# A change to a kernel

A Trainium2 kernel in raw Bass for eight cores. Each change is traced through the code before it is run; then its result is given, and at the end why.

## The inputs

From the reference program:

~~~python
kernel_name = 'mk_hybrid_d1_jaxref_r8_df8f11'
~~~

The reference program's inputs, by name, type and shape, before any split over the cores:

~~~text
L0_attn_a_x: float32 [4, 1024, 128]
L0_attn_a_w_qkv: float32 [128, 384]
L0_attn_a_w_out: float32 [128, 128]
L0_attn_a_b_out: float32 [128]
L0_attn_a_gamma: float32 [128]
L0_attn_a_beta: float32 [128]
L0_attn_b_norm_w: float32 [128]
L0_attn_b_skip_w: float32 [256, 128]
L0_attn_b_in_w: float32 [256, 128]
L0_attn_b_conv_w: float32 [256, 1, 4]
L0_attn_b_conv_b: float32 [256]
L0_attn_b_wd1: float32 [64, 256]
L0_attn_b_wd2: float32 [256, 64]
L0_attn_b_wd2_b: float32 [256]
L0_attn_b_wb: float32 [16, 256]
L0_attn_b_wc: float32 [16, 256]
L0_attn_b_A_log: float32 [256, 16]
L0_attn_b_W_D: float32 [256]
L0_attn_b_out_w: float32 [128, 256]
L0_ffn_w_router: float32 [128, 8]
L0_ffn_fc1_w: float32 [8, 128, 256]
L0_ffn_fc2_w: float32 [8, 128, 128]
L0_ffn_gate_w: float32 [128, 256]
L0_ffn_up_w: float32 [128, 256]
L0_ffn_down_w: float32 [256, 128]
~~~

## The kernel

This version passes the check below. Parts that the changes do not touch are left out, as marked.

~~~python
from contextlib import ExitStack
import concourse.bass as bass
from concourse import mybir
F32 = mybir.dt.float32
F32R = mybir.dt.float32r
BF16 = mybir.dt.bfloat16
ALU = mybir.AluOpType
ACT = mybir.ActivationFunctionType
AX_X = mybir.AxisListType.X
CORES = 8
BATCHES, S, D = 4, 1024, 128
P = 128
TB = S // P
HALF = S // 2
HALVES = S // HALF
CT = HALF // P
H, HD = 16, 8
HG = 4
GROUPS = H // HG
STRIP = P // HG
TERMS = STRIP // HD
E, TOPK, I = 8, 2, 128
NE = E + 2
PARTS = 3
ME, MN, MR, MC = 256, 16, 64, 4
# ... lines 26 to 29 left out
KERN_EPS = 1e-6
SCALE = float(HD) ** -0.5
VW = HD + 1
class Names:
    pass
class Chain:
    def __init__(self, sem):
        self.sem, self.n = sem, 0
    def did(self, ins):
        ins.then_inc(self.sem, 1)
        self.n += 1
    def wait(self, eng):
        eng.wait_ge(self.sem, self.n)
class Tokens:
    def __init__(self, nc, ctx, name):
        sb = lambda n, s: ctx.enter_context(nc.sbuf_tensor(f"{name}_{n}", s, F32))
        sem = lambda n: ctx.enter_context(nc.semaphore(f"{name}_{n}"))
        self.stats, self.moments = sb("stats", [P, TB, 6]), sb("moments", [P, TB, 2])
        self.var_eps, self.rstd = sb("var_eps", [P, TB]), sb("rstd", [P, TB])
        self.var_ready, self.rstd_ready = sem("var_ready"), sem("rstd_ready")
        self.step = Chain(sem("steps"))
    def take(self, dve, tiles, src):
        for t in tiles:
            self.step.did(dve.bn_stats(self.stats[:, t], src(t)))
        self.step.wait(dve)
        for t in tiles:
            self.step.did(dve.bn_aggr(self.moments[:, t], self.stats[:, t]))
        self.step.wait(dve)
        r = slice(tiles[0], tiles[-1] + 1)
        dve.tensor_scalar(self.var_eps[:, r], self.moments[:, r, 1], LN_EPS, None, ALU.add).then_inc(self.var_ready, 1)
    def root(self, pool, k, n, tiles):
        r = slice(tiles[0], tiles[-1] + 1)
        pool.wait_ge(self.var_ready, n + 1)
        pool.tensor_tensor(self.rstd[:, r], self.var_eps[:, r], k.minus_half[:, r], ALU.pow).then_inc(self.rstd_ready, 1)
    def norm(self, dve, t, out, src):
        return dve.tensor_scalar(out, src, self.moments[:, t, 0:1], self.rstd[:, t:t + 1], ALU.subtract, ALU.mult)
# ... lines 66 to 71 stand in the diff
ACT_EXTRA = 12
FIRST_CHUNK = dict(turn_heads=35, heads_out=37, project_heads=40, out_sum=41, out_stats=42, out_scale=43, in_stats=46,
                   in_norm=49, turn_xn=50, xn_out=51, xn_low=51, route=52, compare=52, rank=54, take=57, tanh=57,
                   shares=59, turn_parts=60, parts_out=61)
ON_DVE = "out_sum", "out_stats", "out_scale", "in_stats", "in_norm", "xn_low", "compare", "rank", "take", "shares"
HALF_SETS = {2: (True, False, True, False), 3: (True, False, True, True), 4: (True, True, True, True), 1: (False, False, True, False)}
HALVES_ON_ACT = {2: 1, 4: 3, 9: 1, 13: 3, 14: 3, 16: 3, 22: 3, 27: 3, 31: 3, 32: 3, 36: 1, 38: 3, 40: 3, 41: 3, 42: 3,
                 44: 4, 47: 4, 48: 3, 49: 3, 53: 4, 54: 3, 56: 3, 57: 3, 58: 3, 59: 3, 63: 3}
ON_ACT = [on for m in range(STEPS) for on in HALF_SETS[HALVES_ON_ACT.get(m, 2)]]
PLACE = [sum(ON_ACT[v] == ON_ACT[q] for v in range(q)) for q in range(2 * PAIRS)]
FIRST = ("k", 0, 0), ("q", 0, 0)
COMPACT = ("k", 1), ("k", 0), ("q", 0), ("q", 1)
COMPACT_AT = None, 0, 1, 9
STRIP_TERMS = {"k": ((0, 2), (1, 3)), "q": ((0, 1), (2, 3))}
# ... lines 86 to 93 stand in the diff
            tasks[m] = ("first", stage)
    return tasks
def attention(nc, k, a, ff):
    with ExitStack() as ctx:
        sb = lambda n, s, d=F32: ctx.enter_context(nc.sbuf_tensor("att_" + n, s, d))
        pb = lambda n, w: ctx.enter_context(nc.psum_tensor("att_" + n, [P, w], F32))
        sem = lambda n: ctx.enter_context(nc.semaphore("att_" + n))
        tokens = Tokens(nc, ctx, "att_in")
        w_qk = {"q": sb("w_q", [P, GROUPS, P]), "k": sb("w_k", [P, GROUPS, P])}
        w_v = sb("w_v", [P, D])
        low_rows = sb("low_rows", [P, 4])
        xn, xnT = k.xn, sb("xnT", [P, S])
        high = sb("high", [P, 2, HALF], F32R)
# ... lines 107 to 116 stand in the diff
        weights_loaded, rows_loaded = sem("weights_loaded"), sem("rows_loaded")
        xn_ready, xn_turned, xnT_ready = sem("xn_ready"), sem("xn_turned"), sem("xnT_ready")
        projected, high_ready, first_split = sem("projected"), sem("high_ready"), sem("first_split")
        strips_loaded = [sem(f"strips_loaded{n}") for n in range(len(SPREAD_SETS))]
        v_projected, v_ready = sem("v_projected"), sem("v_ready")
        scored, act_relu, dve_relu, valued = sem("scored"), sem("act_relu"), sem("dve_relu"), sem("valued")
        o_copied, o_turned, o_steps, o_done = sem("o_copied"), sem("o_turned"), sem("o_steps"), sem("o_done")
        block = ctx.enter_context(nc.Block())
        ff.psX = ff.psY = psM
        halves = [slice(h * HALF, (h + 1) * HALF) for h in range(HALVES)]
        tiles = [list(range(h * CT, (h + 1) * CT)) for h in range(HALVES)]
        tasks = misc_tasks()
        weights_total, rows_total = 3 * 16, HG * TERMS * 16
        first_place = scores[1][:, 0:HALF], scores[1][:, HALF:]
        low_of = {"k": 0, "q": 1}
        v_place = (psO[:, :], scores[2][:, 0:HALF])
        def wait_relu(eng, q):
            eng.wait_ge(act_relu if ON_ACT[q] else dve_relu, PLACE[q] + 1)
        def wait_split(eng, which, g, half):
            if (which, g, half) in FIRST:
                eng.wait_ge(first_split, FIRST.index((which, g, half)) + 1)
            else:
                spread = [(COMPACT.index((which, half)), g) in spreads for spreads in SPREAD_SETS].index(True)
                eng.wait_ge(strips_loaded[spread], len(SPREAD_SETS[spread]) * TERMS * 16)
        @block.sync
        def _(sp):
            for h in range(HALVES):
                src = a["x"][halves[h]].rearrange("(t p) d -> p t d", p=P)
                sp.dma_start(k.x[:, tiles[h][0]:tiles[h][-1] + 1], src).then_inc(k.x_loaded[h], 16)
            for j in range(HG):
                for term in range(TERMS):
                    rows = a["low_rows"][j * STRIP + term * HD:j * STRIP + (term + 1) * HD]
                    sp.dma_start(low_rows[j * STRIP + term:(j + 1) * STRIP:TERMS], rows).then_inc(rows_loaded, 16)
            sp.wait_ge(weights_loaded, weights_total)
            def spread_strips(n, g, spread):
                which, half = COMPACT[n]
                heads = slice(g * STRIP, (g + 1) * STRIP)
                for part, ready in enumerate((high_ready, first_split)):
                    sp.wait_ge(ready, len(FIRST) + n + 1)
                    for term in STRIP_TERMS[which][part]:
                        sp.dma_start(qk[which][term::TERMS, g, halves[half]].bitcast(F32),
                                     two_terms[heads, n, part].bitcast(F32)).then_inc(strips_loaded[spread], 16)
            for spread, spreads in enumerate(SPREAD_SETS):
                if spread == len(SPREAD_SETS) - 1:
                    for dst, name in ((k.b_out, "b_out"), (k.gamma, "gamma"), (k.beta, "beta"), (k.before, "before")):
                        sp.dma_start(dst[:, :], a[name].broadcast_to([P, a[name].shape[1]])).then_inc(k.consts_loaded, 16)
                    k.load_ffn_weights(sp)
                for n, g in spreads:
                    spread_strips(n, g, spread)
# ... lines 166 to 172 stand in the diff
            tokens.root(pool, k, 1, tiles[1])
            def split_weight(n):
                wide, (w_high, w_low) = k.ffn_split[n]
                pool.tensor_copy(w_high, wide).then_inc(k.w_high_ready, 1)
                pool.wait_ge(k.w_high_ready, n + 1)
                pool.tensor_tensor(w_low, wide, w_high.bitcast(F32), ALU.subtract).then_inc(k.w_low_ready, 1)
            def spread_parts():
                pool.wait_ge(k.ident_loaded, 16)
                pool.tensor_copy(k.ident_b[:, :], k.ident[:, :]).then_inc(k.spread_ready, 1)
                pool.wait_ge(k.consts_loaded, k.consts_total)
                pool.tensor_copy(k.spread[:, :, :], k.part_rows[:, :].unsqueeze(2).broadcast_to([P, E, P])).then_inc(k.spread_ready, 1)
            pool.wait_ge(weights_loaded, weights_total)
            for which in "kq":
                once = w_qk[which][:, :, :].rearrange("p g (j r) -> p g j r", j=HG)[:, :, :, 0:HD]
                pool.tensor_copy(w_heads[which][:, :].rearrange("p (g j r) -> p g j r", g=GROUPS, j=HG), once).then_inc(ones_set, 1)
            pool.wait_ge(k.consts_loaded, k.consts_total)
            pool.wait_ge(xn_turned, HALVES)
            over = lambda v: v[:, :].unsqueeze(1).broadcast_to([P, TB, D])
            pool.tensor_tensor(k.xn[:, :, :], xn[:, :, :], over(k.b_out), ALU.add).then_inc(k.xn_kept, 1)
            pool.tensor_tensor(k.x[:, :, :], k.x[:, :, :], over(k.beta), ALU.add).then_inc(k.beta_added, 1)
            spread_parts()
            pool.wait_ge(k.ffn_weights_loaded, k.ffn_weights_total)
            for piece in range(len(k.ffn_split)):
                split_weight(piece)
            pool.wait_ge(k.ssm_weights_loaded, k.ssm_weights_total)
            for t in range(MC):
                pool.tensor_tensor(k.conv_w[:, t], k.in_w[:, :], k.conv_w[:, t], ALU.mult).then_inc(k.made_ready, 1)
            pool.tensor_tensor(k.w_d_diag[:, :, :], k.ident[:, :].unsqueeze(1).broadcast_to([P, MT, P]),
                               k.w_d[:, :].unsqueeze(2).broadcast_to([P, MT, P]), ALU.mult).then_inc(k.w_d_ready, 1)
            pool.wait_ge(k.exp_a, 1)
            pool.tensor_scalar(k.neg_a[:, :, :], k.neg_a[:, :, :], -1.0, 1.0, ALU.mult, ALU.mult).then_inc(k.neg_a_ready, 1)
            ff.zero_parts(pool)
            for stage in ff.pool_stages:
                ff.pool_stages[stage](pool, 0)
        @block.scalar
        def _(act):
            act.dma_start(k.ident[:, :], a["ident"]).then_inc(k.ident_loaded, 16)
            act.dma_start(k.minus_half[:, :], a["minus_half"]).then_inc(k.half_loaded, 16)
# ... lines 211 to 219 stand in the diff
                act.wait_ge(scored, q + 1)
                if u >= W_RING:
# ... lines 222 to 228 stand in the diff
            for h in range(HALVES):
                act.wait_ge(xn_turned, h + 1)
                act.copy(xnT[:, halves[h]], scores[0][:, halves[h]]).then_inc(xnT_ready, 1)
            def compact_high(n):
                act.wait_ge(projected, len(FIRST) + n + 1)
                act.copy(two_terms[:, n, 0], psM[:, :]).then_inc(high_ready, 1)
            for n in range(len(FIRST)):
                act.wait_ge(projected, n + 1)
                act.copy(high[:, n], first_place[n]).then_inc(high_ready, 1)
            compact_high(0)
            v_out(0)
            v_out(1)
            for m in range(STEPS + 1):
# ... lines 242 to 249 stand in the diff
                kind, *what = tasks.get(m - 1, ("",))
                if kind == "compact":
                    compact_high(COMPACT.index(tuple(what)))
                for stage in ff.act_stages:
                    if FIRST_CHUNK[stage] == m:
                        ff.act_stages[stage](act, 0)
                if m == STEPS - 3:
                    act.preload_act_table_set("silu_and_others")
        @block.vector
        def _(dve):
            dve.memset(k.low[LOW:LOW + 1, :], 1.0).then_inc(k.zeroed, 1)
            x_tile = lambda t: k.x[:, t]
            def norm(h):
                dve.wait_ge(tokens.rstd_ready, h + 1)
                for t in tiles[h]:
                    tokens.norm(dve, t, xn[:, t], k.x[:, t]).then_inc(xn_ready, 1)
            for h in range(HALVES):
                dve.wait_ge(k.x_loaded[h], 16)
                tokens.take(dve, tiles[h], x_tile)
            norm(0)
            norm(1)
            dve.wait_ge(weights_loaded, weights_total)
            for which, g, _ in FIRST:
                terms = w_qk[which][:, g].rearrange("p (j t c) -> p j c t", j=HG, t=TERMS)
                dve.tensor_copy(w_first[which][:, :].rearrange("p (j c t) -> p j c t", j=HG, t=TERMS), terms).then_inc(xn_ready, 1)
            dve.wait_ge(rows_loaded, rows_total)
            def split(n):
                which, g, half = FIRST[n]
                low = 2 + low_of[which]
                dve.wait_ge(high_ready, n + 1)
                dve.scalar_tensor_tensor(out=qk[which][:, g, halves[half]], in0=high[:, n].bitcast(F32),
                                         scalar=low_rows[:, low:low + 1], in1=first_place[n],
                                         op0=ALU.mult, op1=ALU.add).then_inc(first_split, 1)
            def compact_low(n):
                dve.wait_ge(high_ready, len(FIRST) + n + 1)
                dve.tensor_tensor(two_terms[:, n, 1], psM[:, :], two_terms[:, n, 0].bitcast(F32), ALU.subtract).then_inc(first_split, 1)
            for n in range(len(FIRST)):
                split(n)
            compact_low(0)
            def relu(q):
                u, j = divmod(q, 2)
                dve.wait_ge(scored, q + 1)
                if u >= W_RING:
                    dve.wait_ge(valued, (u - W_RING) // 2 + 1)
                dve.tensor_scalar(w[:, u % W_RING, j], scores[u % RING][:, halves[j]], SCALE, 0.0,
                                  ALU.mult, ALU.max).then_inc(dve_relu, 1)
            step = Chain(o_steps)
# ... lines 297 to 310 stand in the diff
                        relu(q)
                kind, *what = tasks.get(m - 1, ("",))
                if kind == "turn":
                    normalise(*what)
                if kind == "compact":
                    compact_low(COMPACT.index(tuple(what)))
# ... lines 317 to 336 stand in the diff
            pe.wait_ge(k.ident_loaded, 16)
            for h in range(HALVES):
                pe.wait_ge(xn_ready, (h + 1) * CT)
                for t in tiles[h]:
                    mm = pe.transpose(scores[0][:, t * P:(t + 1) * P], xn[:, t], k.ident[:, :])
                mm.then_inc(xn_turned, 1)
            pe.wait_ge(weights_loaded, weights_total)
            for n, (which, g, half) in enumerate(FIRST):
                pe.wait_ge(xnT_ready, half + 1)
                project(which, g, half, first_place[n]).then_inc(projected, 1)
            pe.wait_ge(xnT_ready, HALVES)
            project_heads(*COMPACT[0]).then_inc(projected, 1)
            for h in range(HALVES):
                project_v(h)
            def score(m):
                half, g, kt = m // (GROUPS * TB), m // TB % GROUPS, m % TB
                wait_split(pe, "q", g, half)
                wait_split(pe, "k", g, kt // CT)
                for pair in range(2):
                    u = 2 * m + pair
                    if u == 0:
                        pe.wait_ge(xnT_ready, HALVES)
                    elif u == 1:
                        pe.wait_ge(first_split, len(FIRST))
                    elif u < RING:
                        pe.wait_ge(v_ready, HALVES)
                    for j in range(2):
                        if u >= RING:
                            wait_relu(pe, 2 * (u - RING) + j)
                        r = slice((2 * pair + j) * STRIP, (2 * pair + j + 1) * STRIP)
                        pe.matmul(scores[u % RING][:, halves[j]], qk["k"][r, g, kt * P:(kt + 1) * P],
# ... lines 368 to 381 stand in the diff
                for t in range(CT):
                    mm = pe.transpose(psM[:, t * P:(t + 1) * P], oT[:, b % 2, t * P:(t + 1) * P], k.ident[:, :])
                mm.then_inc(o_turned, 1)
            release = {"turn_heads": (ff.headsT_ready, 1), "project_heads": (ff.y_taken, 1), "turn_xn": (ff.xn_low_ready, 1),
                       "route": (ff.logit_taken, 1), "turn_parts": (ff.partsT_ready, 1)}
            score(0)
            free, turned = (first_split, len(FIRST) + 1), 0
            for m in range(STEPS):
                if m + 1 < STEPS:
                    score(m + 1)
                if m in tasks:
                    pe.wait_ge(*free)
                    kind, *which = tasks[m]
                    if kind == "compact":
                        project_heads(*which).then_inc(projected, 1)
                        free = first_split, len(FIRST) + COMPACT.index(tuple(which)) + 1
# ... lines 398 to 404 stand in the diff
                        ff.pe_stages[which[0]](pe, 0)
# ... lines 406 to 412 stand in the diff
RING_H = 3
NEXT = dict(turn_heads=-1, heads_out=-1, project_heads=-1, out_sum=0, out_stats=0, out_scale=0, out_root=0, add_normed=1,
            in_stats=2, in_root=2, in_norm=3, turn_xn=3, xn_out=4, xn_low=4, route=4, compare=5, rank=6, take=7,
            tanh=8, shares=8, turn_parts=8, parts_out=9)
class Experts:
    def __init__(self, nc, k, ctx, name, first_tile, chunks, after_attention):
        sb = lambda n, s, d=F32: ctx.enter_context(nc.sbuf_tensor(name + "_" + n, s, d))
        sem = lambda n: ctx.enter_context(nc.semaphore(name + "_" + n))
        self.nc, self.k, self.name, self.first_tile, self.chunks, self.after_attention = nc, k, name, first_tile, chunks, after_attention
        self.in_tokens = Tokens(nc, ctx, name + "_in")
        self.xn = sb("xn", [P, CT, D])
        self.xnT = [sb("xnT_" + n, [P, chunks, HALF], F32R) for n in ("high", "low")]
        self.logit, self.rank, self.taken, self.taken_logit = (sb(n, [P, CT, E]) for n in ("logit", "rank", "taken", "taken_logit"))
        self.above, self.equal = sb("above", [P, CT, E, E]), sb("equal", [P, CT, E, E])
        self.logit_sum = sb("logit_sum", [P, CT])
        self.margin, self.half_tanh, self.share, self.rest = (sb(n, [P, CT, E]) for n in ("margin", "half_tanh", "share", "rest"))
        self.parts, self.partsT = sb("parts", [P, CT, P], BF16), sb("partsT", [P, chunks, HALF], BF16)
        self.parts_zeroed, self.step = sem("parts_zeroed"), Chain(sem("steps"))
        self.xn_ready, self.xn_turned, self.xnT_ready, self.xn_low_ready = sem("xn_ready"), sem("xn_turned"), sem("xnT_ready"), sem("xn_low_ready")
        self.routed, self.logit_taken, self.margin_ready, self.tanh_ready = sem("routed"), sem("logit_taken"), sem("margin_ready"), sem("tanh_ready")
        self.parts_ready, self.parts_turned, self.partsT_ready = sem("parts_ready"), sem("parts_turned"), sem("partsT_ready")
        self.pe_stages = {"turn_xn": self.turn_xn, "route": self.route, "turn_parts": self.turn_parts}
        self.act_stages = {"xn_out": self.xn_out, "tanh": self.tanh, "parts_out": self.parts_out}
        self.dve_stages = {"in_stats": self.in_stats, "in_norm": self.in_norm, "xn_low": self.xn_low, "compare": self.compare,
                           "rank": self.rank_experts, "take": self.take_experts, "shares": self.split_shares}
        self.pool_stages = {"in_root": self.in_root}
        if after_attention:
            self.out_tokens = Tokens(nc, ctx, name + "_out")
            self.headsT, self.y, self.yn = sb("headsT", [P, HALF]), sb("y", [P, CT, D]), sb("yn", [P, CT, D])
            self.heads_turned, self.headsT_ready, self.heads_projected = sem("heads_turned"), sem("headsT_ready"), sem("heads_projected")
# ... lines 443 to 457 left out
    def add_normed(self, pool, c):
# ... lines 459 to 461 left out
        for j, t in enumerate(self.tiles(c)):
            pool.tensor_scalar(yn[:, j], yn[:, j], self.out_tokens.rstd[:, t:t + 1], 1.0, ALU.mult, ALU.mult).then_inc(self.yn_ready, 1)
        pool.wait_ge(self.yn_ready, (c + 1) * CT)
        pool.wait_ge(self.k.beta_added, 1)
        pool.tensor_tensor(x, x, yn[:, :, :], ALU.add).then_inc(self.x_added, 1)
# ... lines 467 to 478 left out
    def out_sum(self, dve, c):
        dve.wait_ge(self.k.xn_kept, 1)
        dve.wait_ge(self.heads_projected, c + 1)
        dve.tensor_tensor(self.y[:, :, :], self.psY[:, :].rearrange("p (t d) -> p t d", d=D), self.chunk(self.k.xn, c), ALU.add).then_inc(self.y_taken, 1)
# ... lines 483 to 485 left out
    def out_scale(self, dve, c):
# ... lines 487 to 489 left out
        for j, t in enumerate(self.tiles(c)):
            dve.scalar_tensor_tensor(out=self.yn[:, j], in0=self.y[:, j], scalar=self.out_tokens.moments[:, t, 0:1], in1=self.k.gamma[:, :],
                                     op0=ALU.subtract, op1=ALU.mult).then_inc(self.scaled_ready, 1)
# ... lines 493 to 505 left out
    def compare(self, dve, c):
# ... lines 507 to 509 left out
        of = self.logit[:, :, :].unsqueeze(3).broadcast_to([P, CT, E, E])
        other = self.logit[:, :, :].unsqueeze(2).broadcast_to([P, CT, E, E])
        self.step.did(dve.tensor_tensor(self.above[:, :, :, :], other, of, ALU.is_gt))
        self.step.did(dve.tensor_tensor(self.equal[:, :, :, :], other, of, ALU.is_equal))
    def rank_experts(self, dve, c):
        above, equal, step = self.above[:, :, :, :], self.equal[:, :, :, :], self.step
        before = self.k.before[:, :].rearrange("p (a b) -> p a b", a=E).unsqueeze(1).broadcast_to([P, CT, E, E])
        dve.wait_ge(self.k.consts_loaded, self.k.consts_total)
        step.wait(dve)
        step.did(dve.tensor_tensor(equal, equal, before, ALU.mult))
        step.wait(dve)
        step.did(dve.tensor_tensor(above, above, equal, ALU.add))
        step.wait(dve)
        step.did(dve.tensor_reduce(self.rank[:, :, :], above, AX_X, ALU.add))
    def take_experts(self, dve, c):
        step = self.step
        step.wait(dve)
        step.did(dve.tensor_scalar(self.taken[:, :, :], self.rank[:, :, :], TOPK - 0.5, None, ALU.is_lt))
        step.wait(dve)
        step.did(dve.tensor_tensor(self.taken_logit[:, :, :], self.logit[:, :, :], self.taken[:, :, :], ALU.mult))
        step.wait(dve)
        step.did(dve.tensor_reduce(self.logit_sum[:, :], self.taken_logit[:, :, :], AX_X, ALU.add))
        step.wait(dve)
        dve.scalar_tensor_tensor(out=self.margin[:, :, :], in0=self.logit_sum[:, :].unsqueeze(2).broadcast_to([P, CT, E]),
                                 scalar=-0.5, in1=self.logit[:, :, :], op0=ALU.mult, op1=ALU.add).then_inc(self.margin_ready, 1)
    def split_shares(self, dve, c):
        step, share, rest, parts = self.step, self.share[:, :, :], self.rest[:, :, :], self.parts
        dve.wait_ge(self.parts_zeroed, 1)
        dve.wait_ge(self.tanh_ready, c + 1)
        step.did(dve.tensor_scalar(share, self.half_tanh[:, :, :], 0.5, 0.5, ALU.mult, ALU.add))
        step.wait(dve)
        step.did(dve.tensor_tensor(share, share, self.taken[:, :, :], ALU.mult))
# ... lines 542 to 544 left out
        step.did(dve.tensor_copy(parts[:, :, 0:E], share))
        step.wait(dve)
        step.did(dve.tensor_tensor(rest, share, parts[:, :, 0:E], ALU.subtract))
        step.wait(dve)
        step.did(dve.tensor_copy(parts[:, :, E:2 * E], rest))
# ... lines 550 to 555 left out
    def turn_heads(self, pe, c):
        if c:
            pe.wait_ge(self.partsT_ready, c)
        for j, t in enumerate(self.tiles(c)):
            mm = pe.transpose(self.psX[:, j * P:(j + 1) * P], self.k.heads[:, t], self.k.ident[:, :])
# ... lines 561 to 595 left out
    def run(self, first_done, out=None, beside=None):
        nc, k, chunks, after_attention = self.nc, self.k, self.chunks, self.after_attention
        with ExitStack() as ctx:
            sb = lambda n, s, d=F32: ctx.enter_context(nc.sbuf_tensor(self.name + "_" + n, s, d))
            pb = lambda n: ctx.enter_context(nc.psum_tensor(self.name + "_" + n, [P, HALF], F32))
            sem = lambda n: ctx.enter_context(nc.semaphore(self.name + "_" + n))
# ... lines 602 to 605 left out
            psC, psO = pb("psC"), pb("psO")
# ... lines 607 to 610 left out
            o_copied, o_turned, o_added = sem("o_copied"), sem("o_turned"), sem("o_added")
# ... lines 612 to 635 left out
            def ahead(c, s, by):
                n = c * NE + s + by
                return divmod(n, NE) if n < chunks * NE else None
# ... lines 639 to 675 left out
            def _(act):
# ... lines 677 to 690 left out
                def body(c, s):
# ... lines 692 to 696 left out
                    if s == NE - 1:
# ... lines 698 to 700 left out
                        for cols, _ in parts_of(c, s):
                            act.copy(oT[:, cols], psO[:, cols]).then_inc(o_copied, 1)
# ... lines 703 to 714 left out
            def _(dve):
                def hide(c, s):
                    n = c * NE + s
                    for cols, more in parts_of(c, s):
                        dve.wait_ge(silu_ready, n + 1 + more)
                        if s >= SHARED:
                            m = c * E + s - SHARED
                            dve.wait_ge(c_ready, m + 1)
                            dve.tensor_tensor(silu[:, s % 2, cols], silu[:, s % 2, cols], psC[:, cols], ALU.mult).then_inc(shared_out, 1)
# ... lines 724 to 727 left out
                        dve.tensor_tensor(hidden[:, n % RING_H, cols], silu[:, s % 2, cols], psG[s % 2][:, cols], ALU.mult).then_inc(hidden_ready, 1)
                def body(c, s):
# ... lines 730 to 733 left out
                    if s == NE - 1:
                        if LAST_LOW_ON_DVE and c == chunks - 1:
                            low_out(dve, c, s)
                        for cols, more in parts_of(c, s):
                            x = self.chunk(k.x, c)[:, cols.start // P:cols.stop // P]
                            dve.wait_ge(o_turned, c + 1 + more)
                            dve.tensor_tensor(x, x, out_place(c, more)[:, cols].rearrange("p (t d) -> p t d", d=D), ALU.add).then_inc(o_added, 1)
# ... lines 741 to 755 left out
            def _(pe):
                pe.wait_ge(k.w_low_ready, len(k.ffn_split))
                pe.wait_ge(k.spread_ready, 2)
                def up(c, s):
# ... lines 760 to 763 left out
                    x = [half[:, c] for half in self.xnT]
# ... lines 765 to 773 left out
                def down(c, s):
                    n, e = c * NE + s, ORDER[s]
                    if s == 0 and c:
                        pe.wait_ge(o_copied, c)
                    for cols, more in parts_of(c, s):
                        pe.wait_ge(high_ready, n + 1 + more)
                        pe.matmul(psO[:, cols], w2[0][:, e], hidden_high[:, n % RING_H, cols], start=(s == 0), stop=False)
                        pe.matmul(psO[:, cols], w2[1][:, e], hidden_high[:, n % RING_H, cols], start=False, stop=False)
                        pe.wait_ge(*low_signal(c, s, more))
                        pe.matmul(psO[:, cols], w2[0][:, e], hidden_low[:, n % RING_H, cols], start=False, stop=(s == NE - 1 and cols.stop == HALF)).then_inc(down_done, 1)
                def turn_out(c):
# ... lines 785 to 787 left out
                    for cols, more in parts_of(c, NE - 1):
                        pe.wait_ge(o_copied, c + 1 + more)
# ... lines 790 to 824 left out
PAD = 4
# ... lines 826 to 848 left out
AT_DECAY = dict(normalise=2, xT_out=3, channels_out=16, low_out=17, magnitude=20, soften=21, columns=26, dx_out=33)
SPREAD_AT = ("first", "first", "turn", "convolve", "lower")
CONVOLVE_AT = 1, 3, 5, 7
AT_UNIT = dict(make_delta=11, feed_own=14, store=10, residual=21)
class StateSpace:
    BESIDE = dict(take=0, root=1, normalise=1, turn=2, xT_out=3, convolve0=3, convolve1=4,
                  channels0=5, channels1=5, lower=5, low_out=6, raise_z=6, magnitude=7, soften=8, make_delta=8, suffix=9)
    def __init__(self, nc, k, ctx, experts):
        sb = lambda n, s, d=F32: ctx.enter_context(nc.sbuf_tensor("ssm_" + n, s, d))
        sem = lambda n: ctx.enter_context(nc.semaphore("ssm_" + n))
        self.nc, self.k, self.experts = nc, k, experts
        self.stats, self.moments = sb("stats", [P, TB, 6]), sb("moments", [P, TB, 2])
        self.squares, self.roots, self.neg_mean = sb("squares", [P, 2, TB]), sb("roots", [P, 2, TB]), sb("neg_mean", [P, TB])
        self.shift = sb("shift", [P, TB])
# ... lines 863 to 866 left out
        self.step = Chain(sem("steps"))
        self.squares_ready, self.roots_ready, self.xr_ready = sem("squares_ready"), sem("roots_ready"), sem("xr_ready")
        self.turned, self.xT_ready, self.halo_ready = sem("turned"), sem("xT_ready"), sem("halo_ready")
# ... lines 870 to 879 left out
    def take(self, dve, h):
        step, r, var = self.step, self.rows[h], self.moments[:, self.rows[h], 1]
        for t in self.tiles[h]:
            step.did(dve.bn_stats(self.stats[:, t], self.k.x[:, t]))
        step.wait(dve)
        for t in self.tiles[h]:
            step.did(dve.bn_aggr(self.moments[:, t], self.stats[:, t]))
        step.wait(dve)
        dve.tensor_scalar(self.squares[:, 0, r], var, LN_EPS, None, ALU.add).then_inc(self.squares_ready, 1)
        dve.tensor_scalar(self.squares[:, 1, r], var, 1.0 + LN_EPS, LN_EPS * LN_EPS, ALU.mult, ALU.add).then_inc(self.squares_ready, 1)
        dve.tensor_scalar(self.neg_mean[:, r], self.moments[:, r, 0], -1.0, None, ALU.mult).then_inc(self.squares_ready, 1)
    def root(self, pool, h):
        r = self.rows[h]
        pool.wait_ge(self.squares_ready, 3 * (h + 1))
        half = self.k.minus_half[:, :].rearrange("p (a t) -> p a t", a=2)
        pool.tensor_tensor(self.roots[:, :, r], self.squares[:, :, r], half, ALU.pow).then_inc(self.roots_ready, 1)
    def normalise_own(self, act, h):
        act.wait_ge(self.roots_ready, HALVES + 1)
        act.wait_ge(self.turned, h)
# ... lines 899 to 901 left out
    def scaled(self, pool, out, t, root):
        return pool.tensor_scalar(out, self.k.x[:, t], self.neg_mean[:, t:t + 1], self.roots[:, root, t:t + 1], ALU.add, ALU.mult)
    def normalise(self, pool, h):
        pool.wait_ge(self.roots_ready, h + 1)
        if h:
            pool.wait_ge(self.turned, h)
        for j, t in enumerate(self.tiles[h]):
            self.scaled(pool, self.xr[:, j], t, 1).then_inc(self.xr_ready, 1)
    def turn(self, pe, h, psT):
        pe.wait_ge(self.xr_ready, (h + 1) * CT)
        for j in range(CT):
            mm = pe.transpose(psT[:, j * P:(j + 1) * P], self.xr[:, j], self.k.ident[:, :])
        mm.then_inc(self.turned, 1)
    def xT_out(self, act, h, psT):
        act.wait_ge(self.turned, h + 1)
        act.mul(self.xT[:, h, PAD:], psT[:, :], self.k.norm_w[:, 0:1]).then_inc(self.xT_ready, 1)
    def convolve(self, pe, h, e, psC):
# ... lines 919 to 921 left out
        for t in range(MC):
            first = PAD + 1 - MC + t
            mm = pe.matmul(psC[:, :], self.k.conv_w[:, t, e * P:(e + 1) * P], self.xT[:, h, first:first + HALF], start=(t == 0), stop=(t == MC - 1))
        mm.then_inc(self.conv_done, 1)
    def convolve_tap(self, pe, h, t, psC):
# ... lines 927 to 929 left out
        first = PAD + 1 - MC + t
        for e in range(MT):
            mm = pe.matmul(psC[e][:, :], self.k.conv_w[:, t, e * P:(e + 1) * P], self.xT[:, h, first:first + HALF], start=(t == 0), stop=(t == MC - 1))
# ... lines 933 to 949 left out
    def load_b(self, sp, i):
        h, n = UNITS[i]
        row = FEED_PLACE[i] % ROWS
        sp.dma_start(self.b_all[:, row], self.k.bc_rows[n:n + 1, self.halves[h]].broadcast_to([P, HALF])).then_inc(self.b_loaded[row], 16)
# ... lines 954 to 969 left out
    def make_delta(self, dve, h, psZ):
        dve.wait_ge(self.soft_ready, (h + 1) * SOFT_STEPS)
        for e in range(MT):
            dve.scalar_tensor_tensor(out=self.delta[:, e, self.halves[h]], in0=psZ[e][:, :], scalar=0.0, in1=self.soft[:, e],
                                     op0=ALU.max, op1=ALU.add).then_inc(self.delta_ready, 1)
    def add_up(self, dve):
        first = self.halves[0]
        dve.wait_ge(self.suffix_set, 1 + MT)
        for e in range(MT):
            dve.wait_ge(self.delta_ready, e + 1)
            later = self.delta[:, e, first]
            dve.tensor_tensor_scan(self.suffix[:, e, HALF - 2::-1], self.one[:, 0:1].broadcast_to([P, HALF - 1]), later[:, HALF - 1:0:-1],
                                   0.0, ALU.mult, ALU.add).then_inc(self.suffix_ready, 1)
            dve.scalar_tensor_tensor(out=self.dx[:, e, first], in0=self.delta[:, e, first], scalar=self.k.keep[:, 0:1],
                                     in1=self.xs[:, e, first], op0=ALU.mult, op1=ALU.mult).then_inc(self.dx_ready, 1)
    def feed_on_pool(self, pool, i):
# ... lines 986 to 988 left out
        b = self.b_all[:, place % ROWS].unsqueeze(1).broadcast_to([P, MT, HALF])
        pool.tensor_tensor(self.feed[:, i % SSM_RING], self.dx[:, :, cols], b, ALU.mult).then_inc(self.pool_feed, 1)
    def feed_own(self, dve):
        cols = self.halves[HALVES - 1]
        for e in range(MT):
            dve.wait_ge(self.delta_ready, (HALVES - 1) * MT + e + 1)
            dve.tensor_tensor(self.dx[:, e, cols], self.delta[:, e, cols], self.xs[:, e, cols], ALU.mult).then_inc(self.dx_ready, 1)
    def at(self, eng, name, s):
# ... lines 997 to 1011 left out
        if name == "pool":
            if "root" in here:
                self.root(eng, 0)
            if "normalise" in here:
                self.normalise(eng, 0)
        if name == "pe":
            if "turn" in here:
                eng.wait_ge(ff.partsT_ready, ff.chunks)
                self.turn(eng, 0, psX)
# ... lines 1021 to 1048 left out
    def run(self):
        nc, k, xs, xT, halves = self.nc, self.k, self.xs, self.xT, self.halves
        delta, dx, feed, suffix = self.delta, self.dx, self.feed, self.suffix
        with ExitStack() as ctx:
            sb = lambda n, s, d=F32: ctx.enter_context(nc.sbuf_tensor("ssm_" + n, s, d))
            pb = lambda n: ctx.enter_context(nc.psum_tensor("ssm_" + n, [P, HALF], F32))
            sem = lambda n: ctx.enter_context(nc.semaphore("ssm_" + n))
# ... lines 1056 to 1094 left out
            def feed_on_dve(dve, i):
# ... lines 1096 to 1101 left out
                b = bank[:, :].unsqueeze(1).broadcast_to([P, MT, HALF])
                dve.tensor_tensor(feed[:, i % SSM_RING], dx[:, :, halves[h]], b, ALU.mult).then_inc(dve_feed, 1)
# ... lines 1104 to 1107 left out
            def multiply_out(pool, n):
# ... lines 1109 to 1113 left out
                c = c_all[:, n % ROWS].unsqueeze(1).broadcast_to([P, MT, HALF])
                pool.tensor_tensor(part_place(n), state[:, OWN_AT[n] % SSM_RING], c, ALU.mult).then_inc(pool_out, 1)
            @block.sync
            def _(sp):
# ... lines 1118 to 1120 left out
                def load_c(n):
                    if n >= ROWS:
                        wait_out(sp, n - ROWS)
                    sp.dma_start(c_all[:, n % ROWS], k.bc_rows[MN + n:MN + n + 1, halves[own]].broadcast_to([P, HALF])).then_inc(c_loaded[n % ROWS], 16)
# ... lines 1125 to 1135 left out
            def _(pool):
# ... lines 1137 to 1139 left out
                pool.tensor_tensor(self.shift[:, r], self.neg_mean[:, r], self.roots[:, 1, r], ALU.mult).then_inc(self.roots_ready, 1)
                def residual():
# ... lines 1142 to 1145 left out
                    pool.tensor_tensor(own_x, own_x, resid[:, :, :], ALU.add).then_inc(resid_added, 1)
# ... lines 1147 to 1156 left out
            def _(act):
                def decay(j):
                    i, e = divmod(j, MT)
# ... lines 1160 to 1180 left out
                for j in range(len(UNITS) * MT):
                    if j == AT_DECAY["normalise"]:
# ... lines 1183 to 1212 left out
            def _(dve):
# ... lines 1214 to 1216 left out
                def shrink(i):
                    n = UNITS[i][1]
                    for e in range(MT):
                        j = i * MT + e
                        dve.wait_ge(decay_ready, j + 1)
                        dve.scalar_tensor_tensor(out=feed[:, i % SSM_RING, e], in0=decay_place(i, e)[0], scalar=1.0, in1=feed[:, i % SSM_RING, e],
                                                 op0=ALU.mult, op1=ALU.mult, accum_out=carry[:, n, e:e + 1]).then_inc(walked, 1)
                def scan(i):
                    n = UNITS[i][1]
                    for e in range(MT):
# ... lines 1227 to 1234 left out
                        dve.tensor_tensor_scan(state[:, i % SSM_RING, e], decay_place(i, e)[0], made, carry[:, n, e:e + 1], ALU.mult, ALU.add).then_inc(walked, 1)
                        if not OUT_ON_POOL[n]:
                            dve.wait_ge(walked, j + 1)
                            dve.wait_ge(c_loaded[n % ROWS], (n // ROWS + 1) * 16)
                            dve.tensor_tensor(part_place(n)[:, e], state[:, i % SSM_RING, e], c_all[:, n % ROWS], ALU.mult).then_inc(dve_out, 1)
                self.take(dve, own)
                dve.wait_ge(self.xT_ready, 1)
                dve.tensor_scalar(xT[:, own, 0:PAD], xT[:, 0, HALF:], k.keep[:, 0:1], None, ALU.mult).then_inc(self.halo_ready, 1)
# ... lines 1243 to 1257 left out
                for e in range(MT):
                    dve.wait_ge(gate_ready, e + 1)
                    dve.wait_ge(y_summed, e + 1)
                    dve.tensor_tensor(y[:, e], psY[e][:, :], gate[:, e], ALU.mult).then_inc(y_ready, 1)
                dve.wait_ge(resid_added, 1)
                for e in range(MT):
# ... lines 1264 to 1266 left out
                    dve.tensor_tensor(own_x, own_x, psOut[e][:, :].rearrange("p (t d) -> p t d", d=D), ALU.add).then_inc(out_added, 1)
            @block.tensor
            def _(pe):
                def spread_row(row, h, out):
                    pe.matmul(out[:, :], k.ident[0:LOW, row:row + 1].broadcast_to([LOW, P]), k.low[0:LOW, halves[h]],
# ... lines 1272 to 1308 left out
                early_spreads("first")
                for _ in range(WARM_OWN):
                    pe.matmul(psX[1][:, :], k.ident_b[:, :], k.spread[:, 0:HALF // P], start=True, stop=True)
                early_spreads("turn")
                self.turn(pe, own, psT)
# ... lines 1314 to 1362 left out
def build_program(nc, a, out):
    with ExitStack() as ctx:
        sb = lambda n, s, d=F32: ctx.enter_context(nc.sbuf_tensor(n, s, d))
        sem = lambda n: ctx.enter_context(nc.semaphore(n))
        k = Names()
        k.x, k.xn, k.heads = (sb(n, [P, TB, D]) for n in ("x", "xn", "heads"))
# ... lines 1369 to 1371 left out
        k.minus_half = sb("minus_half", [P, TB])
        k.before = sb("before", [P, E * E])
# ... lines 1374 to 1393 left out
        def load_weights(early):
# ... lines 1395 to 1410 left out
            def load_ssm_weights(sp):
                tiles = lambda name: a[name].rearrange("(t p) c -> p t c", p=P)
                sp.wait_ge(k.zeroed, 2)
                for dst, src in ((k.norm_w[:, :], a["norm_w"]), (k.skip_w[:, :], a["skip_w"]), (k.in_w[:, :], a["in_w"]),
                                 (k.conv_w[:, :, :], a["conv_w"].unsqueeze(0).broadcast_to([P, MC, ME])),
# ... lines 1416 to 1431 left out
def layout(inp):
    import numpy as np
    g = {n.replace("L0_attn_a_", "a_").replace("L0_attn_b_", "b_").replace("L0_ffn_", "f_"): np.asarray(v) for n, v in inp.items()}
    qkv = g["a_w_qkv"].reshape(D, H, 3, HD)
    strips = lambda w: np.tile(w[:, :, None, :], (1, 1, TERMS, 1)).reshape(D, GROUPS, P)
# ... lines 1437 to 1446 left out
    term = np.arange(P) % STRIP // HD
# ... lines 1448 to 1452 left out
    r["minus_half"] = np.full((P, TB), -0.5, np.float32)
    return {n: np.ascontiguousarray(v) for n, v in r.items()}
def own_inputs(x, c):
    import numpy as np
    first = c % HALVES == 0
    halves = x[c // HALVES].reshape(HALVES, HALF, D)
    return {
        "x": np.ascontiguousarray(halves[::-1] if first else halves).reshape(S, D),
        "keep": np.full((P, 1), 0.0 if first else 1.0, np.float32),
# ... lines 1462 to 1474 left out
~~~

## The check

Each version is built for the chip and then run in the instruction-level simulator with its race detector on. The run must end, and the outputs must be finite and agree with the reference within bounds. A version can fail by a data race, a semaphore race, a deadlock, NaN or inf, wrong values, a read of memory that it has not written, or a refusal by the build. The simulator fills memory that was never written with NaN and refuses most reads of bytes that still belong to an earlier tile. The race detector takes semaphore waits and drains, with what follows from them, as order. Queue order serves between TensorE's matmuls and transposes, except in the row-tile case below; on another engine it does not order a compute instruction's write after an earlier compute instruction's read, whatever the distance. It also counts as data races, when nothing orders them, two engines on one PSUM bank and 32-partition quadrant, reads included; two matmuls from different row tiles of one tiling mode into one bank and quadrant; and two Pool instructions in which different Q7 cores both read or both write the same 16 partitions, the cores being counted from each operand's start partition. A wait on an engine's compute instruction covers its earlier compute instructions. Most reads of SBUF or PSUM bytes last written under another tensor's name are refused, padding included.

## Change 1, to the kernel above

~~~diff
--- before.py
+++ after.py
@@ -66,6 +66,7 @@
 STEPS = HALVES * GROUPS * TB
 PAIRS = 2 * STEPS
 BLOCKS = HALVES * GROUPS
+BANKED = BLOCKS // 2
 RING = 3
 WARM_START = 8
 W_RING = 6
@@ -86,8 +87,8 @@
 SPREAD_SETS = ((0, 0),), ((0, 1), (1, 1), (2, 1)), ((1, 2), (2, 2), (0, 2)), ((1, 3), (2, 3), (0, 3)), ((3, 0), (3, 1), (3, 2), (3, 3))
 def misc_tasks():
     tasks = {m: ("compact", which, half) for (which, half), m in zip(COMPACT, COMPACT_AT) if m is not None}
-    for b in range(BLOCKS - 1):
-        tasks[(b + 1) * TB + (1 if b + 1 == GROUPS else 6)] = ("turn", b)
+    for b in range(BANKED - 1):
+        tasks[(b + 1) * 2 * TB + (1 if (b + 1) * 2 == GROUPS else 6)] = ("turn", b)
     for stage, m in FIRST_CHUNK.items():
         if stage in ("turn_heads", "project_heads", "turn_xn", "route", "turn_parts"):
             assert m not in tasks
@@ -107,10 +108,10 @@
         two_terms = sb("two_terms", [P, len(COMPACT), 2, HALF], F32R)
         w_heads, w_first = ({which: sb(f"w_{part}_{which}", [P, P]) for which in "qk"} for part in ("heads", "first"))
         qk = {"q": sb("q", [P, GROUPS, S], F32R), "k": sb("k", [P, GROUPS, S], F32R)}
-        v_in = sb("v_in", [P, TB, H * VW + STRIP - VW])
+        v_in = sb("v_in", [P, TB, (2 * H - 1) * VW + STRIP])
         w = sb("w", [P, W_RING, 2, HALF])
         oT = sb("oT", [P, 2, HALF])
-        den, inv_den = sb("den", [P, CT, HG]), sb("inv_den", [P, CT, HG])
+        den, inv_den = sb("den", [P, CT, HG, 2]), sb("inv_den", [P, CT, HG, 2])
         scores = [pb(f"scores{j}", 2 * HALF) for j in range(RING)]
         psO, psM = pb("psO", HALF), pb("psM", HALF)
         ones_set = sem("ones_set")
@@ -166,7 +167,10 @@
             k.load_ssm_weights(sp)
         @block.gpsimd
         def _(pool):
-            pool.memset(v_in[:, :, :], 1.0).then_inc(ones_set, 1)
+            pool.memset(v_in[:, :, :], 0.0).then_inc(ones_set, 1)
+            pool.wait_ge(ones_set, 1)
+            own_columns = v_in[:, :, 0:2 * H * VW].rearrange("p t (h c) -> p t h c", c=2 * VW)
+            pool.memset(own_columns[:, :, :, HD:VW], 1.0).then_inc(ones_set, 1)
             pool.memset(k.wd2[:, :], 0.0).then_inc(k.zeroed, 1)
             pool.wait_ge(k.half_loaded, 16)
             tokens.root(pool, k, 0, tiles[0])
@@ -211,9 +215,9 @@
             for dst, name in ((w_qk["k"][:, :, :], "w_k"), (w_qk["q"][:, :, :], "w_q"), (w_v[:, :], "w_v")):
                 act.dma_start(dst, a[name]).then_inc(weights_loaded, 16)
             def v_out(h):
-                act.wait_ge(ones_set, 1)
+                act.wait_ge(ones_set, 2)
                 act.wait_ge(v_projected, h + 1)
-                out = v_in[:, h * CT:(h + 1) * CT, 0:H * VW].rearrange("p t (h c) -> p t h c", c=VW)[:, :, :, 0:HD]
+                out = v_in[:, h * CT:(h + 1) * CT, 0:2 * H * VW].rearrange("p t (h c) -> p t h c", c=2 * VW)[:, :, :, 0:HD]
                 act.copy(out, v_place[h].rearrange("p (t h d) -> p t h d", t=CT, d=HD)).then_inc(v_ready, 1)
             def relu(q):
                 u, j = divmod(q, 2)
@@ -222,7 +226,7 @@
                     act.wait_ge(valued, (u - W_RING) // 2 + 1)
                 act.activation(w[:, u % W_RING, j], scores[u % RING][:, halves[j]], ACT.Relu, scale=SCALE).then_inc(act_relu, 1)
             def o_out(b):
-                act.wait_ge(valued, (b + 1) * TB)
+                act.wait_ge(valued, (b + 1) * 2 * TB)
                 if b >= 2:
                     act.wait_ge(o_turned, b - 1)
                 act.copy(oT[:, b % 2], psO[:, :]).then_inc(o_copied, 1)
@@ -242,8 +246,8 @@
                 for q in range(4 * m, 4 * m + 4):
                     if q < 2 * PAIRS and ON_ACT[q]:
                         relu(q)
-                if m and m % TB == 0:
-                    o_out(m // TB - 1)
+                if m and m % (2 * TB) == 0:
+                    o_out(m // (2 * TB) - 1)
                 if m == STEPS // 2 + 4:
                     act.wait_ge(k.ssm_weights_loaded, k.ssm_weights_total)
                     act.activation(k.neg_a[:, :, :], k.a_log[:, :, :], ACT.Exp).then_inc(k.exp_a, 1)
@@ -297,14 +301,15 @@
             def normalise(b):
                 t = psM[:, :].rearrange("p (t h c) -> p t h c", t=CT, h=HG)
                 dve.wait_ge(o_turned, b + 1)
-                step.did(dve.tensor_scalar(den[:, :, :], t[:, :, :, HD], KERN_EPS, None, ALU.add))
+                step.did(dve.tensor_scalar(den[:, :, :, :], t[:, :, :, HD:2 * VW:VW], KERN_EPS, None, ALU.add))
                 step.wait(dve)
-                step.did(dve.reciprocal(inv_den[:, :, :], den[:, :, :]))
+                step.did(dve.reciprocal(inv_den[:, :, :, :], den[:, :, :, :]))
                 step.wait(dve)
-                half, g = b // GROUPS, b % GROUPS
-                out = k.heads[:, half * CT:(half + 1) * CT, g * HG * HD:(g + 1) * HG * HD].rearrange("p t (h d) -> p t h d", d=HD)
-                dve.tensor_tensor(out, t[:, :, :, 0:HD], inv_den[:, :, :].unsqueeze(3).broadcast_to([P, CT, HG, HD]),
-                                  ALU.mult).then_inc(o_done, 1)
+                for odd in range(2):
+                    half, g = divmod(2 * b + odd, GROUPS)
+                    out = k.heads[:, half * CT:(half + 1) * CT, g * HG * HD:(g + 1) * HG * HD].rearrange("p t (h d) -> p t h d", d=HD)
+                    dve.tensor_tensor(out, t[:, :, :, odd * VW:odd * VW + HD], inv_den[:, :, :, odd].unsqueeze(3).broadcast_to([P, CT, HG, HD]),
+                                      ALU.mult).then_inc(o_done, 1)
             for m in range(STEPS + 1):
                 for q in range(4 * m, 4 * m + 4):
                     if q < 2 * PAIRS and not ON_ACT[q]:
@@ -317,20 +322,20 @@
                 for stage in ff.dve_stages:
                     if FIRST_CHUNK[stage] == m:
                         ff.dve_stages[stage](dve, 0)
-            normalise(BLOCKS - 1)
+            normalise(BANKED - 1)
         @block.tensor
         def _(pe):
             def project(which, g, half, out):
                 pe.wait_ge(xn_ready, TB + 1 + [at[0] for at in FIRST].index(which))
                 return pe.matmul(out, w_first[which][:, :], xnT[:, halves[half]], start=True, stop=True)
             def project_heads(which, half):
-                pe.wait_ge(ones_set, 3)
+                pe.wait_ge(ones_set, 4)
                 return pe.matmul(psM[:, :], w_heads[which][:, :], xnT[:, halves[half]], start=True, stop=True)
             def project_v(h):
                 for j in range(CT):
                     mm = pe.matmul(v_place[h][:, j * P:(j + 1) * P], xnT[:, (h * CT + j) * P:(h * CT + j + 1) * P], w_v[:, :], start=True, stop=True)
                 mm.then_inc(v_projected, 1)
-            pe.wait_ge(ones_set, 1)
+            pe.wait_ge(ones_set, 2)
             ones = v_in[:, 0:CT, 0:P]
             for _ in range(WARM_START):
                 pe.matmul(psO[:, :], ones[:, 0], ones, start=True, stop=True)
@@ -368,14 +373,15 @@
                                   qk["q"][r, g, halves[half]], start=True, stop=True).then_inc(scored, 1)
             def values(m):
                 g, kt, b = m // TB % GROUPS, m % TB, m // TB
-                if kt == 0:
+                if kt == 0 and g % 2 == 0:
                     pe.wait_ge(v_ready, HALVES)
                     if b:
-                        pe.wait_ge(o_copied, b)
+                        pe.wait_ge(o_copied, b // 2)
                 for j in range(HG):
                     wait_relu(pe, 4 * m + j)
-                    mm = pe.matmul(psO[j * STRIP:(j + 1) * STRIP, :], v_in[:, kt, (g * HG + j) * VW:(g * HG + j) * VW + STRIP], w[:, (2 * m + j // 2) % W_RING, j % 2],
-                                   start=(kt == 0), stop=(kt == TB - 1))
+                    first = (2 * (g * HG + j) - g % 2) * VW
+                    mm = pe.matmul(psO[j * STRIP:(j + 1) * STRIP, :], v_in[:, kt, first:first + STRIP], w[:, (2 * m + j // 2) % W_RING, j % 2],
+                                   start=(kt == 0 and g % 2 == 0), stop=(kt == TB - 1 and g % 2 == 1))
                 mm.then_inc(valued, 1)
             def turn(b):
                 pe.wait_ge(o_copied, b + 1)
@@ -398,7 +404,7 @@
                     elif kind == "turn":
                         turn(*which)
                         turned += 1
-                        free = o_done, turned
+                        free = o_done, 2 * turned
                     else:
                         if which[0] == "turn_heads":
                             pe.wait_ge(o_done, GROUPS)
@@ -406,7 +412,7 @@
                         free = release[which[0]]
                 values(m)
             pe.wait_ge(*free)
-            turn(BLOCKS - 1)
+            turn(BANKED - 1)
 ORDER = tuple(range(E, NE)) + tuple(range(E))
 SHARED = NE - E
 WARM, WARM_LOW = 18, 7
~~~

### Trace

1. The diff, in order:
   - `BANKED = BLOCKS // 2` = 4.
   - `misc_tasks` has three turns instead of seven.
   - `v_in` row becomes 31·9+32 = 311 floats (was 167); `den`, `inv_den` gain a last dim of 2.
   - Pool sets `v_in` to 0.0, waits on itself, then sets 1.0 in selected columns (`ones_set` 1, 2).
   - `v_out` waits 2 and writes with head pitch 18.
   - `o_out` waits `(b+1)*16` on `valued` and runs every 16 steps.
   - `normalise` makes two `o_done` increments; the last call is `BANKED - 1`.
   - `project_heads` waits `ones_set` 4; warm-up waits 2.
   - `values` changes the `o_copied` wait, stationary slice, `start` and `stop`.
   - `free` becomes `o_done, 2*turned`; the last turn is 3.

2. Who writes `v_in`? `own_columns` covers 0..287 as 16 heads × 18; `[HD:VW]` is offset 8. Head h holds V at 18h..18h+7, 1.0 at 18h+8, zeros at 18h+9..18h+17. Columns 288..310 stay zero. The second memset overlaps the first, and `pool.wait_ge(ones_set, 1)` stands between them. ACT writes V after `ones_set` 2, so both memsets are finished. Both Pool operands start at partition 0, so cores keep their own partitions.

3. Does any other wait on `ones_set` carry an old count? Increments are memset 1, memset 2, then the two `w_heads` copies 3 and 4, all on Pool. `project_heads` waits 4, `v_out` 2, warm-up 2. The counts agree. Warm-up reads columns 0..127 of `v_in`; ACT overwrites them only after `v_projected`, which comes from later PE instructions, and matmuls complete in order. Closed.

4. Stationary slice, `first = (2h - g%2)*9`, 32 columns.
   - g=0, j=0: first 0; output rows 0..7 V0, row 8 its sum, rows 9..17 zero contribution, rows 18..26 head 1, rows 27..31 zero.
   - g=1, j=0 (h=4): first 63; columns 63..71 are the zero tail of head 3, so rows 0..8 receive zero; rows 9..16 receive V4 and row 17 the sum.
   - g=3, j=3 (h=15): first 29·9 = 261, end 293 ≤ 311. Columns 288..292 are memset zeros.

   Rows 18 and up hold finite leftovers from other heads. They reach psM but no heads output reads them.

5. Does the accumulation survive across two groups? For g even, kt=0, `start` clears the bank on the strip's quadrant only; each j has its own 32-partition strip. At g odd, kt=0, `start` is false and the bits are set, so the matmul adds. The Trainium skill's PSUM page says groups in different quadrants are independent, and that bits stay until the next `first_mm`. No other matmul writes psO between: scores use other tensors, and tasks use psM. `stop` comes at kt=7 with g odd. Rows 0..8 get zero times finite w in the odd group, and rows 9..17 likewise in the even group; w is written before each read by `wait_relu`.

6. `o_copied` reuse. Block b=2 (m=16) waits 1, b=4 waits 2, b=6 waits 3. ACT runs `o_out` at m=16, 32, 48, 64 with `valued` 16, 32, 48, 64. `valued` gains one per m, so at m=16 ACT waits for `values(15)`. PE then stands at `values(16)`, waiting for `o_copied` 1. ACT's earlier relus at m=16 need `scored` from `score(16)`, issued during m=15, so there is no cycle. At m=48 the first relu's ring wait is (96-6)//2+1 = 46, already met. The last `o_out(3)` runs because the range is STEPS+1. Could a psO write meet ACT's read? The even-g wait prevents it; odd g needs none, since the copy has not started before `valued` reaches the pair's total.

7. `oT[:, b%2]`: `o_out(2)` waits `o_turned` 1, `o_out(3)` waits 2. Turns 0 and 1 are at m=22 and 33. Closed by those waits.

8. Tasks: b=0 gives 16+6 = 22; b=1 gives 32+1 = 33; b=2 gives 48+6 = 54. FIRST_CHUNK PE stages are 35, 40, 50, 52, 60, so the assertion holds. `turn(1)` at 33 needs `o_copied` 2, made at ACT m=32 after `values(31)`. It also waits `free` = `o_done` 2, made by `normalise(0)` at DVE m=23. `normalise(1)` at DVE m=34 needs scores of m=34, issued at PE m=33 before the turn. It brings `o_done` to 4. PE at 35 waits 4 through `free`, and again in `pe.wait_ge(o_done, GROUPS)`. All four groups of half 0 are then in `k.heads`.

9. Later: `turn(2)` at 54 waits `logit_taken` from route; then `free` = `o_done` 6, made at DVE m=55, awaited at m=60. After the loop `free` is `partsT_ready`, then `turn(3)` and `normalise(3)` give half 1, groups 2 and 3. The b → (half, g) map is 0:(0,0),(0,1); 1:(0,2),(0,3); 2:(1,0),(1,1); 3:(1,2),(1,3). It matches m//8.

10. `normalise` operands. `t[..., HD:2*VW:VW]` is 8:18:9, indices 8 and 17, the two denominators. Output reads are c = 0..7 and 9..16. Patterns have partition plus three free dims, as `out` had. One tensor input is PSUM, the other SBUF. Could `inv_den` be rewritten while the second multiply of the previous call reads it? The next write follows `o_turned` b+2, whose turn follows a PE wait for both increments: 2 before turn 1, 4 before `turn_heads` and turn 2, 6 at m=60 before turn 3. The same waits protect psM. If `free` had stayed at `turned`, this would have been open; `2 * turned` closes it.

11. Space: `v_in` grows 8·144·4 = 4608 bytes per partition, and the two small tensors 64 each, 4736 in all. The printed attention tensors come to about 102 KB; the FFN and state-space weights are allocated in left-out lines, so the total cannot be formed.

12. Weighing: no count, slice or slot disagrees. The riskiest new access is the odd group's unflagged accumulation into psO beside rows of the even group; the zero columns set before `ones_set` 2 and the even-only `start` close it. The next is `inv_den` reuse, closed by `free = o_done, 2 * turned`. What remains is unseen SBUF room. The forecast is a pass.

Verdict before the run: it passes the check (chance of passing: 90 in 100).

### Result

The version passed the check.

## Why change 1 passed

A near version failed with a data race:

~~~text
RaceCondition: Single-core race (core 0)
WRITE(att_v_in) without proper synchronization with prior op READ(att_v_in) which is PE instruction #8, but this WRITE is only synchronized with PE instructions through #0.
Prior Instruction I-1220 :  PE Matmult out=[dt.float32@att_psO_set:[[512, 128], [1, 512]]] in=[dt.float32@att_v_in_set:[[2488, 128], [311, 4], [1, 128]], dt.float32@att_v_in_set:[[2488, 128], [1, 128]]] start_tensor_calc=True stop_tensor_calc=True tile_size=(128, 128) tile_position=(0, 0) 
Current Instruction I-186 :  PL Memset wait:S[att_ones_set]>=1 out=[dt.float32@att_v_in_set+8:[[2488, 128], [311, 8], [18, 16]]] mode=Const constant=1065353216  update:S[att_ones_set]++1
~~~

From that version to this one:

~~~diff
--- before.py
+++ after.py
@@ -336,5 +336,5 @@
                     mm = pe.matmul(v_place[h][:, j * P:(j + 1) * P], xnT[:, (h * CT + j) * P:(h * CT + j + 1) * P], w_v[:, :], start=True, stop=True)
                 mm.then_inc(v_projected, 1)
-            pe.wait_ge(ones_set, 1)
+            pe.wait_ge(ones_set, 2)
             ones = v_in[:, 0:CT, 0:P]
             for _ in range(WARM_START):
~~~

Setting up `v_in` now takes two Pool memsets: 0.0 over everything, then 1.0 through `own_columns[:, :, :, HD:VW]`. Each adds 1 to `ones_set`. The easiest place to break is the PE warm-up, whose matmuls read columns 0..127 of `v_in` tiles 0..3. The second memset writes columns 8, 26, ..., 116 inside that range. Here `pe.wait_ge(ones_set, 2)` stands before `ones = v_in[:, 0:CT, 0:P]`, so both memsets are finished before the first read.

The near version waits for 1. PE may then start its reads when the zero memset ends, while Pool's `wait_ge(ones_set, 1)` opens at the same count and nothing makes Pool wait for PE. The message names this pair: PE instruction #8 reading `att_v_in` into `att_psO`, and I-186, the Memset at offset 8 with pattern `[18, 16]`, ordered with PE only through #0. The deciding rule is the check's: an overlapping read and write on two engines need a semaphore order. In the kernel before the change one memset filled `v_in`, so a wait for 1 covered the only fill.

The other consumers were moved along with it: `v_out` waits for 2 and `project_heads` for 4. `values` is held by `v_ready`, which ACT raises only after its own wait for 2.

On a chip. No chip run of this version is shown, and a pass in the simulator leaves that open.

The trace in hindsight. The forecast was right. Step 3 decided it: it asked whether any `ones_set` wait kept an old count, placed the increments as memsets 1 and 2 and copies 3 and 4, and found the warm-up at 2. Step 2 named only ACT as ordered after both memsets, and step 12 ranked psO accumulation and `inv_den` reuse as riskier than the warm-up read that the near version broke. Step 10 is false where it says that with `turned` alone the reuse would have been open, and step 12 repeats it by naming `free = o_done, 2 * turned` as what closes `inv_den`. Each `normalise` writes `den` and then waits on `step` before it rewrites `inv_den`, and a wait on that later DVE instruction covers the previous call's multiplies. For psM, PE has by the next psM task waited in `values` for DVE relus queued after that `normalise`, or for `o_done` 4 before `turn_heads`. The other steps hold. Step 11 rested on left-out lines for the SBUF total; the passing build settles that doubt. The pass is also consistent with step 5 on unflagged accumulation. It does not show that `2 * turned` is needed; a version with `turned` alone was not run.

To carry over. When one initialising write becomes two that both raise the same semaphore, recount every wait on it, including those of warm-up work whose values are never used. Check that each reader waits for the last write that overlaps its range.
